# A change to a kernel

A Trainium2 kernel in Tile. Each change is traced through the code before it is run; then its result is given, and at the end why.

## The inputs

From the reference program:

~~~python
kernel_name = 'mk_sandwich_d1_jaxref_r4_343e3b'
_drawn_inputs = setup_inputs
def setup_inputs(seed: int=0):
    np.random.seed(seed)
    _w = jnp.asarray
    def _L0_attn_setup():
        import jax, jax.numpy as jnp
        import numpy as np
        H = 16
        G = 4
        THETA = 10000.0
        def _rope(x, cos, sin):
            x0 = x[..., ::2]
            x1 = x[..., 1::2]
            r0 = x0 * cos - x1 * sin
            r1 = x0 * sin + x1 * cos
            return jnp.stack([r0, r1], axis=-1).reshape(x.shape)
        key = jax.random.key(seed)
        ks = jax.random.split(key, 5)
        B, S, D = (2, 512, 256)
        return {'x': jax.random.normal(ks[0], (B, S, D), jnp.float32), 'Wq': jax.random.normal(ks[1], (D, D), jnp.float32) * 0.02, 'Wk': jax.random.normal(ks[2], (D, D // G), jnp.float32) * 0.02, 'Wv': jax.random.normal(ks[3], (D, D // G), jnp.float32) * 0.02, 'Wo': jax.random.normal(ks[4], (D, D), jnp.float32) * 0.02}
    _L0_attn_in = _L0_attn_setup()
    def _L0_ffn_setup():
        import jax, jax.numpy as jnp
        import numpy as np
        THRESH_FACTOR = 0.7
        def ternary_quantize(w):
            delta = THRESH_FACTOR * jnp.mean(jnp.abs(w))
            return jnp.where(w > delta, 1.0, jnp.where(w < -delta, -1.0, 0.0)).astype(w.dtype)
        key = jax.random.key(seed)
        k1, k2, k3 = jax.random.split(key, 3)
        B, S, D_IN, D_OUT = (8, 1024, 256, 256)
        inp = {'input': jax.random.normal(k1, (B, S, D_IN), dtype=jnp.float32), 'weight': jax.random.normal(k2, (D_OUT, D_IN), dtype=jnp.float32) * (1.0 / np.sqrt(D_IN)), 'alpha': jnp.ones((1,), dtype=jnp.float32), 'bias': jax.random.normal(k3, (D_OUT,), dtype=jnp.float32) * (1.0 / np.sqrt(D_IN))}
        return inp
    _L0_ffn_in = _L0_ffn_setup()
    _d = {'L0_attn_x': _L0_attn_in['x'], 'L0_attn_Wq': _L0_attn_in['Wq'], 'L0_attn_Wk': _L0_attn_in['Wk'], 'L0_attn_Wv': _L0_attn_in['Wv'], 'L0_attn_Wo': _L0_attn_in['Wo'], 'L0_ffn_weight': _L0_ffn_in['weight'], 'L0_ffn_alpha': _L0_ffn_in['alpha'], 'L0_ffn_bias': _L0_ffn_in['bias']}
    _x0 = _d['L0_attn_x']
    _d['L0_attn_x'] = jax.random.normal(jax.random.fold_in(jax.random.key(seed), 1), (8, 1024, 256), dtype=_x0.dtype)
    del _x0
    return _d
def setup_inputs(seed=0):
    import zlib
    import numpy as np
    out = dict(_drawn_inputs(seed))
    spreads = {}
    factors = {'L0_attn_Wq': 3.738, 'L0_attn_Wk': 3.697, 'L0_ffn_bias': 8.0}
    for name, (base, spread) in spreads.items():
        noise = np.random.default_rng([zlib.crc32(name.encode()), seed]).standard_normal(out[name].shape)
        drawn = base * np.exp(spread * noise) if base else spread * noise
        out[name] = jnp.asarray(drawn.astype(out[name].dtype))
    for name, factor in factors.items():
        out[name] = (out[name] * factor).astype(out[name].dtype)
    return out
~~~

## The kernel

This version passes the check below.

~~~python
from contextlib import ExitStack
import concourse.bass as bass
import concourse.tile as tile
from concourse import mybir
from concourse.masks import make_identity
from concourse._compat import with_exitstack
F32 = mybir.dt.float32
F32R = mybir.dt.float32r
AF = mybir.ActivationFunctionType
ALU = mybir.AluOpType
AX = mybir.AxisListType
PSUM = bass.MemoryType.PSUM
DRAM = bass.MemoryType.DRAM
P = 128
H = 16
HKV = 4
G = H // HKV
HD = 16
UT = 4
UQ = UT * P
EPS = 1e-5
THRESH_FACTOR = 0.7
@with_exitstack
def kernel_body(
    ctx: ExitStack,
    tc: tile.TileContext,
    x: bass.AP,
    w_q: bass.AP,
    w_k: bass.AP,
    w_v: bass.AP,
    w_o: bass.AP,
    ffn_w: bass.AP,
    alpha: bass.AP,
    bias: bass.AP,
    cos: bass.AP,
    sin: bass.AP,
    out: bass.AP,
):
    nc = tc.nc
    B, S, D = x.shape
    DK = HKV * HD
    ROT = D + DK
    QKV = ROT + DK
    ND = D // P
    NK = S // P
    UPB = S // UQ
    NU = B * UPB
    const = ctx.enter_context(tc.tile_pool(name="const", bufs=1))
    xp = ctx.enter_context(tc.tile_pool(name="xp", bufs=2))
    small = ctx.enter_context(tc.tile_pool(name="small", bufs=4))
    work = ctx.enter_context(tc.tile_pool(name="work", bufs=2))
    qkp = ctx.enter_context(tc.tile_pool(name="qkp", bufs=1))
    qsp = ctx.enter_context(tc.tile_pool(name="qsp", bufs=2))
    ep = ctx.enter_context(tc.tile_pool(name="ep", bufs=5))
    avp = ctx.enter_context(tc.tile_pool(name="avp", bufs=6))
    tailp = ctx.enter_context(tc.tile_pool(name="tailp", bufs=1))
    dram = ctx.enter_context(tc.tile_pool(name="dram", bufs=3, space=DRAM))
    ps_sc = ctx.enter_context(tc.tile_pool(name="ps_sc", bufs=3, space=PSUM))
    ps_av = ctx.enter_context(tc.tile_pool(name="ps_av", bufs=1, space=PSUM))
    ps_m = ctx.enter_context(tc.tile_pool(name="ps_m", bufs=1, space=PSUM))
    def load_x(u, tag, bufs):
        b, half = divmod(u, UPB)
        t = xp.tile([P, UT, D], F32, tag=tag, name=f"{tag}_{u}", bufs=bufs)
        nc.sync.dma_start(
            out=t, in_=x[b, half * UQ : (half + 1) * UQ, :].rearrange("(t p) d -> p t d", p=P)
        )
        return t
    x_sb = {0: load_x(0, "x", 2)}
    ident = const.tile([P, P], F32, name="ident")
    make_identity(nc, ident)
    ident_r = const.tile([P, P], F32R, name="ident_r")
    nc.vector.tensor_copy(ident_r, ident)
    wqkv = const.tile([P, ND, QKV], F32, name="wqkv")
    for src, lo, n in ((w_q, 0, D), (w_k, D, DK), (w_v, ROT, DK)):
        nc.scalar.dma_start(
            out=wqkv[:, :, lo : lo + n], in_=src.rearrange("(c p) n -> p c n", p=P)
        )
    cos_sb = const.tile([P, NK, ROT // 2], F32, name="cos_sb")
    sin_sb = const.tile([P, NK, ROT], F32, name="sin_sb")
    for half in range(UPB):
        ts = slice(half * UT, (half + 1) * UT)
        nc.sync.dma_start(out=cos_sb[:, ts, :], in_=cos[:, ts, :])
        nc.sync.dma_start(out=sin_sb[:, ts, :], in_=sin[:, ts, :])
        if half == 0:
            x_sb[1] = load_x(1, "x", 2)
    wo_sb = const.tile([P, ND, D], F32, name="wo_sb")
    nc.scalar.dma_start(out=wo_sb, in_=w_o.rearrange("(c p) n -> p c n", p=P))
    bias_bc = const.tile([P, D], F32, name="bias_bc")
    nc.scalar.dma_start(out=bias_bc, in_=bias.partition_broadcast(P))
    alpha_bc = const.tile([P, 1], F32, name="alpha_bc")
    nc.scalar.dma_start(out=alpha_bc, in_=alpha.partition_broadcast(P))
    mhalf = const.tile([P, UT], F32, name="mhalf")
    nc.gpsimd.memset(mhalf, -0.5)
    k_st, v_aug = [], []
    for i in range(3):
        k_st.append(const.tile([P, 2, S], F32R, name=f"k_st{i}"))
        v_aug.append(const.tile([P, NK, HKV, 32], F32, name=f"v_aug{i}"))
    def fill_constant_parts(i):
        for a in range(2):
            nc.gpsimd.memset(k_st[i][64 * a + 32 : 64 * a + 64].bitcast(F32), -1.0)
        nc.gpsimd.memset(v_aug[i], 1.0)
    spare = [True]
    def psum(shape, name, dtype=F32):
        if spare[0]:
            return ps_sc.tile(shape, dtype, tag="sc", name=name)
        return ps_m.tile(shape, dtype, tag="m", name=name)
    wt = const.tile([P, ND, D], F32R, name="wt")
    def prepare_ffn_weight():
        ones = work.tile([P, P], F32, tag="xn", name="ones")
        nc.gpsimd.memset(ones, 1.0)
        fw = tailp.tile([P, ND, D], F32, tag="a", name="fw")
        nc.scalar.dma_start(out=fw, in_=ffn_w.rearrange("(c p) d -> p c d", p=P))
        part = small.tile([P, 1], F32, tag="part", name="part")
        nc.vector.tensor_reduce(part, fw, AX.XY, ALU.add, apply_absolute_value=True)
        tot = psum([P, 1], "tot")
        nc.tensor.matmul(tot, ones, part, start=True, stop=True)
        delta = small.tile([P, 2], F32, tag="delta", name="delta")
        nc.vector.tensor_scalar(
            delta[:, 0:1], tot, 1.0 / (D * D), THRESH_FACTOR, ALU.mult, ALU.mult
        )
        nc.vector.tensor_scalar(delta[:, 1:2], delta[:, 0:1], -1.0, None, ALU.mult)
        up = tailp.tile([P, ND, D], F32, tag="xn2", name="up")
        down = tailp.tile([P, ND, D], F32, tag="x1", name="down")
        nc.vector.tensor_scalar(up, fw, delta[:, 0:1], None, ALU.is_gt)
        nc.vector.tensor_scalar(down, fw, delta[:, 1:2], None, ALU.is_lt)
        nc.vector.tensor_tensor(up, up, down, ALU.subtract)
        pt = psum([P, ND, D], "pt_w")
        for oc in range(ND):
            for dc in range(ND):
                nc.tensor.transpose(
                    pt[:, dc, oc * P : (oc + 1) * P], up[:, oc, dc * P : (dc + 1) * P], ident
                )
        nc.vector.tensor_copy(wt, pt)
    def ln_stats(mv, src, t):
        st = small.tile([P, 6], F32, tag="bnst", name="bnst")
        nc.vector.bn_stats(st, src)
        nc.vector.bn_aggr(mv[:, t, :], st)
    def ln_scales(mv):
        sc = small.tile([P, 2, UT], F32, tag="lnsc", name="lnsc")
        nc.gpsimd.tensor_scalar(sc[:, 0, :], mv[:, :, 0], -1.0, 0.0, ALU.mult, ALU.add)
        ve = small.tile([P, UT], F32, tag="lnve", name="lnve")
        nc.gpsimd.tensor_scalar(ve, mv[:, :, 1], EPS, 1.0, ALU.add, ALU.mult)
        nc.gpsimd.tensor_tensor(sc[:, 1, :], ve, mhalf, ALU.pow)
        return sc
    def ln_apply(dst, src, sc, t):
        nc.gpsimd.tensor_scalar(
            dst, src, sc[:, 0, t : t + 1], sc[:, 1, t : t + 1], ALU.add, ALU.mult
        )
    def new_mv(name):
        return small.tile([P, UT, 2], F32, tag="mv", name=name)
    def transposed(src, tag, name, split=False):
        pt = psum([P, 2, ND, P], f"pt_{name}")
        for t in range(2):
            for c in range(ND):
                nc.tensor.transpose(pt[:, t, c, :], src[:, t, c * P : (c + 1) * P], ident)
        if not split:
            dst = work.tile([P, 2, ND, P], F32, tag=tag, name=name)
            nc.scalar.copy(dst, pt)
            return dst
        hi = work.tile([P, 2, ND, P], F32R, tag=tag + "h", name=name + "h")
        lo = work.tile([P, 2, ND, P], F32R, tag=tag + "l", name=name + "l")
        nc.scalar.copy(hi, pt)
        nc.vector.tensor_tensor(lo, pt, hi.bitcast(F32), ALU.subtract)
        return hi, lo
    q_st, dq = {}, {}
    class Project:
        def __init__(self, u):
            self.u = u
            self.b, self.half = divmod(u, UPB)
            self.xt = {}
            mv = new_mv(f"mv0_{u}")
            for t in range(UT):
                ln_stats(mv, x_sb[u][:, t, :], t)
            self.sc = ln_scales(mv)
            self.rot = qkp.tile([P, UT, ROT], F32, tag="rot", name=f"rot_{u}")
            self.hi = qkp.tile([P, 3, UQ], F32R, tag="hi", name=f"hi_{u}")
            self.lo = qkp.tile([P, 3, UQ], F32R, tag="lo", name=f"lo_{u}")
        def x(self, p):
            u = self.u
            xn = work.tile([P, 2, D], F32, tag="xn", name=f"xn_{u}_{p}")
            for t in range(2):
                ln_apply(xn[:, t, :], x_sb[u][:, 2 * p + t, :], self.sc, 2 * p + t)
            self.xt[p] = transposed(xn, "xt", f"xt_{u}_{p}")
        def p(self, t):
            u, ts, xt = self.u, self.half * UT + t, self.xt[t // 2]
            pq = psum([P, QKV], f"pq_{u}_{t}")
            for c in range(ND):
                nc.tensor.matmul(
                    pq, xt[:, t % 2, c, :], wqkv[:, c, :], start=(c == 0), stop=(c == ND - 1)
                )
            t1 = work.tile([P, ROT], F32, tag="t1", name=f"t1_{u}_{t}")
            t2 = work.tile([P, ROT], F32, tag="t2", name=f"t2_{u}_{t}")
            nc.vector.tensor_tensor(
                t1.rearrange("p (i e) -> p i e", e=2),
                pq[:, :ROT].rearrange("p (i e) -> p i e", e=2),
                cos_sb[:, ts, :].unsqueeze(2).to_broadcast([P, ROT // 2, 2]),
                ALU.mult,
            )
            nc.vector.tensor_tensor(
                t2[:, 0::2], pq[:, 1:ROT:2], sin_sb[:, ts, 0::2], ALU.mult
            )
            nc.vector.tensor_tensor(
                t2[:, 1::2], pq[:, 0:ROT:2], sin_sb[:, ts, 1::2], ALU.mult
            )
            nc.scalar.copy(
                v_aug[self.b % 3][:, ts, :, 0:HD],
                pq[:, ROT:].rearrange("p (r d) -> p r d", d=HD),
            )
            nc.gpsimd.tensor_tensor(self.rot[:, t, :], t1, t2, ALU.add)
        def q(self, p):
            u = self.u
            tok = slice(2 * p * P, 2 * (p + 1) * P)
            pt = psum([P, ND, 2, P], f"ptq_{u}_{p}")
            for c in range(ND):
                for t in range(2):
                    nc.tensor.transpose(
                        pt[:, c, t, :], self.rot[:, 2 * p + t, c * P : (c + 1) * P], ident
                    )
            qt = work.tile([P, ND, 2 * P], F32, tag="qt", name=f"qt_{u}_{p}")
            nc.scalar.copy(qt, pt.rearrange("p c t k -> p c (t k)"))
            hi, lo = self.hi[:, 0:ND, tok], self.lo[:, 0:ND, tok]
            nc.gpsimd.tensor_scalar(hi, qt, 1.0, 0.0, ALU.mult, ALU.add)
            nc.gpsimd.tensor_tensor(lo, qt, hi.bitcast(F32), ALU.subtract)
        def k(self):
            u = self.u
            pt = psum([DK, UQ], f"ptk_{u}")
            for t in range(UT):
                nc.tensor.transpose(pt[:, t * P : (t + 1) * P], self.rot[:, t, D:ROT], ident)
            qt = work.tile([P, UQ], F32, tag="qt", name=f"kt_{u}")
            nc.scalar.copy(qt[:DK], pt)
            hi, lo = self.hi[:DK, ND, :], self.lo[:DK, ND, :]
            nc.gpsimd.tensor_scalar(hi, qt[:DK], 1.0, 0.0, ALU.mult, ALU.add)
            nc.gpsimd.tensor_tensor(lo, qt[:DK], hi.bitcast(F32), ALU.subtract)
            dk, dq[u] = [], []
            for i, part in enumerate((self.hi, self.lo)):
                dk.append(dram.tile([DK, UQ], F32, tag=f"dk{i}", name=f"dk{i}_{u}"))
                nc.sync.dma_start(out=dk[i], in_=part[0:DK, ND, :].bitcast(F32))
                dq[u].append(dram.tile([P, ND, UQ], F32, tag=f"dq{i}", name=f"dq{i}_{u}"))
                nc.sync.dma_start(out=dq[u][i], in_=part[:, 0:ND, :].bitcast(F32))
            keys = slice(self.half * UQ, (self.half + 1) * UQ)
            for band, i in enumerate((0, 1, 0)):
                for a in range(2):
                    rows = slice(64 * a + HD * band, 64 * a + HD * band + HD)
                    nc.sync.dma_start(
                        out=k_st[self.b % 3][rows, :, keys].bitcast(F32),
                        in_=dk[i].rearrange("(r a d) t -> a d r t", a=2, d=HD)[a],
                    )
    def stack_queries(u):
        q_st[u] = qsp.tile([P, G, 2, UQ], F32R, tag="qs", name=f"qs_{u}")
        for band, i in enumerate((0, 0, 1)):
            for a in range(2):
                rows = slice(64 * a + HD * band, 64 * a + HD * band + HD)
                nc.sync.dma_start(
                    out=q_st[u][rows].bitcast(F32),
                    in_=dq[u][i][64 * a : 64 * a + 64].rearrange("(j d) c t -> d j c t", d=HD),
                )
    mx = {}
    NROW = 3 * HD
    def max_half(n, r2):
        i, m = divmod(n, NK)
        u, j = divmod(i, G)
        ch, t = divmod(m, UT)
        ks = k_st[(u // UPB) % 3]
        if m == 0 and r2 == 0:
            mx[i] = small.tile([P, 2, UT, 2, 2], F32, tag="mx", name=f"mx_{i}")
        sc = ps_sc.tile([P, 2, 512], F32, tag="sc", name=f"sm_{i}_{m}_{r2}")
        for a in range(2):
            rows = slice(64 * a, 64 * a + NROW)
            nc.tensor.matmul(
                sc[:, a, :],
                q_st[u][rows, j, r2, t * P : (t + 1) * P],
                ks[rows, r2, ch * 512 : (ch + 1) * 512],
                start=True,
                stop=True,
            )
        nc.vector.tensor_reduce(mx[i][:, ch, t, :, r2], sc, AX.X, ALU.max)
    mhl = {}
    def shift_split(i):
        m = mx.pop(i)
        mc = small.tile([P, UT, 2, 2], F32, tag="mc", name=f"mc_{i}")
        nc.vector.tensor_tensor(mc, m[:, 0], m[:, 1], ALU.max)
        hl = mhl[i] = small.tile([P, UT, 2, 2, 2], F32R, tag="mhl", name=f"mhl_{i}")
        nc.vector.tensor_copy(hl[:, :, :, 0, :], mc)
        nc.vector.tensor_tensor(
            hl[:, :, :, 1, :], mc, hl[:, :, :, 0, :].bitcast(F32), ALU.subtract
        )
    def shift_rows(i):
        u, j = divmod(i, G)
        hl = mhl.pop(i)
        pm = psum([8, UQ], f"pm_{i}", F32R)
        for t in range(UT):
            nc.tensor.transpose(
                pm[:, t * P : (t + 1) * P],
                hl[:, t].rearrange("p a l r -> p (a l r)"),
                ident_r,
            )
        mh = work.tile([8, UQ], F32, tag="mh", name=f"mh_{i}")
        nc.scalar.copy(mh, pm.bitcast(F32))
        for a in range(2):
            for l in range(2):
                row, src = 64 * a + NROW + l, 4 * a + 2 * l
                nc.sync.dma_start(
                    out=q_st[u][row : row + 1, j, :, :].bitcast(F32), in_=mh[src : src + 2, :]
                )
    es, av_ps, av_sb = {}, {}, {}
    def exp_half(n, r2):
        i, kt = divmod(n, NK)
        u, j = divmod(i, G)
        ks = k_st[(u // UPB) % 3]
        sc = ps_sc.tile([P, 2, 512], F32, tag="sc", name=f"se_{i}_{kt}_{r2}")
        for a in range(2):
            rows = slice(64 * a, 64 * a + NROW + 2)
            nc.tensor.matmul(
                sc[:, a, :],
                ks[rows, r2, kt * P : (kt + 1) * P],
                q_st[u][rows, j, r2, :],
                start=True,
                stop=True,
            )
        e = es[n, r2] = ep.tile([P, 2, 512], F32, tag="e", name=f"e_{i}_{kt}_{r2}")
        nc.scalar.activation(e, sc, AF.Exp, scale=1.0 / D**0.5)
    def av_step(n):
        i, kt = divmod(n, NK)
        u, j = divmod(i, G)
        va = v_aug[(u // UPB) % 3]
        if kt == 0:
            av_ps[0] = ps_av.tile([P, UQ], F32, tag="av", name=f"av_{i}")
        e = [es.pop((n, r2)) for r2 in range(2)]
        for r in (1, 2, 3, 0):
            nc.tensor.matmul(
                av_ps[0][32 * r : 32 * r + 32, :],
                va[:, kt, r, :],
                e[r // 2][:, r % 2, :],
                start=(kt == 0),
                stop=(kt == NK - 1),
            )
        if kt == NK - 1:
            a = avp.tile([P, UQ], F32, tag="avsb", name=f"avsb_{i}")
            nc.scalar.copy(a, av_ps[0])
            av_sb[u, j] = a
    class Tail:
        def __init__(self, u):
            self.u = u
            self.xr = load_x(u, "xr", 1)
            self.a = tailp.tile([P, UT, D], F32, tag="a", name=f"a_{u}")
            self.mv = new_mv(f"mv1_{u}")
            self.on, self.ot, self.xs = {}, {}, {}
        def n(self, t):
            u = self.u
            pt = psum([P, G, HKV, 32], f"po_{u}_{t}")
            for j in range(G):
                nc.tensor.transpose(
                    pt[:, j].rearrange("p r d -> p (r d)"),
                    av_sb[u, j][:, t * P : (t + 1) * P],
                    ident,
                )
            rec = small.tile([P, G, HKV], F32, tag="rec", name=f"rec_{u}_{t}")
            nc.vector.reciprocal(rec, pt[:, :, :, HD])
            if t % 2 == 0:
                self.on[t // 2] = work.tile([P, 2, D], F32, tag="on", name=f"on_{u}_{t}")
            nc.vector.tensor_tensor(
                self.on[t // 2][:, t % 2, :].rearrange("p (r j d) -> p j r d", r=HKV, d=HD),
                pt[:, :, :, 0:HD],
                rec.unsqueeze(3).to_broadcast([P, G, HKV, HD]),
                ALU.mult,
            )
        def o(self, p):
            self.ot[p] = transposed(self.on[p], "ot", f"ot_{self.u}_{p}")
        def w(self, p):
            pa = psum([P, 2, D], f"pa_{self.u}_{p}")
            for t in range(2):
                for c in range(ND):
                    nc.tensor.matmul(
                        pa[:, t, :],
                        self.ot[p][:, t, c, :],
                        wo_sb[:, c, :],
                        start=(c == 0),
                        stop=(c == ND - 1),
                    )
            nc.scalar.copy(self.a[:, 2 * p : 2 * p + 2, :], pa)
            for t in range(2 * p, 2 * p + 2):
                ln_stats(self.mv, self.a[:, t, :], t)
            if p == 1:
                self.middle()
        def middle(self):
            u, a = self.u, self.a
            sc = ln_scales(self.mv)
            x1 = self.x1 = tailp.tile([P, UT, D], F32, tag="x1", name=f"x1_{u}")
            mv = new_mv(f"mv2_{u}")
            for t in range(UT):
                ln_apply(a[:, t, :], a[:, t, :], sc, t)
                nc.gpsimd.tensor_tensor(x1[:, t, :], a[:, t, :], self.xr[:, t, :], ALU.add)
                ln_stats(mv, x1[:, t, :], t)
            sc = ln_scales(mv)
            self.xn2 = tailp.tile([P, UT, D], F32, tag="xn2", name=f"xn2_{u}")
            for t in range(UT):
                ln_apply(self.xn2[:, t, :], x1[:, t, :], sc, t)
            self.ff = tailp.tile([P, UT, D], F32, tag="a", name=f"f_{u}")
            self.mv = new_mv(f"mv3_{u}")
        def x(self, p):
            self.xs[p] = transposed(
                self.xn2[:, 2 * p : 2 * p + 2, :], "xt2", f"xt2_{self.u}_{p}", split=True
            )
        def f(self, p):
            pf = psum([P, 2, D], f"pf_{self.u}_{p}")
            for t in range(2):
                for i in range(2 * ND):
                    nc.tensor.matmul(
                        pf[:, t, :],
                        self.xs[p][i // ND][:, t, i % ND, :],
                        wt[:, i % ND, :],
                        start=(i == 0),
                        stop=(i == 2 * ND - 1),
                    )
            f = self.ff[:, 2 * p : 2 * p + 2, :]
            nc.vector.scalar_tensor_tensor(
                f, pf, alpha_bc, bias_bc.unsqueeze(1).to_broadcast([P, 2, D]), ALU.mult, ALU.add
            )
            for t in range(2 * p, 2 * p + 2):
                ln_stats(self.mv, self.ff[:, t, :], t)
            if p == 1:
                self.end()
        def end(self):
            b, half = divmod(self.u, UPB)
            sc = ln_scales(self.mv)
            for t in range(UT):
                ln_apply(self.ff[:, t, :], self.ff[:, t, :], sc, t)
                nc.gpsimd.tensor_tensor(
                    self.x1[:, t, :], self.x1[:, t, :], self.ff[:, t, :], ALU.add
                )
            nc.sync.dma_start(
                out=out[b, half * UQ : (half + 1) * UQ, :].rearrange("(t p) d -> p t d", p=P),
                in_=self.x1,
            )
    LEAD = 12
    SPU = G * NK
    NSTEP = NU * SPU
    todo = {}
    def at(step, f, *args):
        todo.setdefault(max(step, -LEAD), []).append((f, args))
    projects, tails = {}, {}
    def begin_project(u):
        projects[u] = Project(u)
    def begin_tail(u):
        tails[u] = Tail(u)
    def part(of, u, name, *args):
        getattr(of[u], name)(*args)
    def load(u):
        x_sb[u] = load_x(u, "x", 2)
    P_PARTS = (("x", 0), ("x", 1), ("p", 0), ("p", 1), ("q", 0), ("p", 2), ("p", 3), ("q", 1), ("k",))
    T_PARTS = (
        (0, "n", 0), (2, "n", 1), (3, "o", 0), (5, "n", 2), (6, "w", 0), (8, "n", 3),
        (9, "o", 1), (11, "w", 1), (18, "x", 0), (20, "x", 1), (22, "f", 0), (24, "f", 1),
    )
    for u in range(2, NU):
        start = SPU * u - LEAD - 4 - 2 * SPU
        at(start - 8, load, u)
        at(start - 1, begin_project, u)
        for k, (name, *args) in enumerate(P_PARTS):
            at(start + 1 + (k * SPU) // len(P_PARTS), part, projects, u, name, *args)
        at(SPU * (u - 1) + 1, stack_queries, u)
    for u in range(NU - 1):
        start = SPU * (u + 1) + 2
        at(start - 1, begin_tail, u)
        for k, name, *args in T_PARTS:
            at(start + k, part, tails, u, name, *args)
    with tc.manual_schedule(engines={mybir.EngineType.PE}):
        begin_project(0)
        fill_constant_parts(0)
        begin_project(1)
        for u in range(2):
            for name, *args in P_PARTS:
                part(projects, u, name, *args)
            stack_queries(u)
        prepare_ffn_weight()
        fill_constant_parts(1)
        fill_constant_parts(2)
        spare[0] = False
        for n in range(-LEAD, NSTEP + 1):
            for r2 in range(2):
                if 0 <= n < NSTEP:
                    exp_half(n, r2)
                if n + LEAD < NSTEP:
                    max_half(n + LEAD, r2)
                if r2 == 0 and n > 0:
                    av_step(n - 1)
            if n + LEAD < NSTEP and (n + LEAD) % NK == NK - 1:
                shift_split((n + LEAD) // NK)
            if NK <= n + LEAD <= NSTEP and (n + LEAD) % NK == 0:
                shift_rows((n + LEAD) // NK - 1)
            for f, args in todo.pop(n, ()):
                f(*args)
        spare[0] = True
        begin_tail(NU - 1)
        for _, name, *args in T_PARTS:
            part(tails, NU - 1, name, *args)
def _tables(S, D, DK):
    import numpy as np
    inv = np.float32(1.0) / np.float32(10000.0) ** (
        np.arange(0, D, 2, dtype=np.float32) / np.float32(D)
    )
    ang = np.arange(S, dtype=np.float32)[:, None] * inv[None, :]
    ang = np.concatenate([ang] + [ang[:, : HD // 2]] * (DK // HD), axis=1)
    c, s = np.cos(ang), np.sin(ang)
    sin = np.stack([-s, s], axis=-1).reshape(S, D + DK)
    return [
        np.ascontiguousarray(a.reshape(S // P, P, -1).transpose(1, 0, 2)).astype(np.float32)
        for a in (c, sin)
    ]
_INS = [
    "L0_attn_x",
    "L0_attn_Wq",
    "L0_attn_Wk",
    "L0_attn_Wv",
    "L0_attn_Wo",
    "L0_ffn_weight",
    "L0_ffn_alpha",
    "L0_ffn_bias",
]
def kernel(**inputs):
    import numpy as np
    import concourse.bacc as bacc
    from concourse.bass_utils import run_bass_kernel_spmd
    nc = bacc.Bacc("TRN2", target_bir_lowering=False, num_devices=1)
    given = {name: np.ascontiguousarray(inputs[name]) for name in _INS}
    shape = given["L0_attn_x"].shape
    cos, sin = _tables(shape[1], shape[2], given["L0_attn_Wk"].shape[1])
    given["rope_cos"], given["rope_sin"] = cos, sin
    arrays, args = {}, []
    for name, a in given.items():
        arrays[f"in_{name}"] = a
        args.append(
            nc.dram_tensor(
                f"in_{name}", a.shape, mybir.dt.from_np(a.dtype), kind="ExternalInput"
            ).ap()
        )
    args.append(nc.dram_tensor("out_x", shape, F32, kind="ExternalOutput").ap())
    with tile.TileContext(nc, schedule_with_timeline_sim=True) as tc:
        kernel_body(tc, *args)
    r = run_bass_kernel_spmd(nc, [arrays], core_ids=[0])
    return r.results[0]["out_x"]
~~~

## The check

Each version is built for the chip and then run in the instruction-level simulator with its race detector on. The run must end, and the outputs must be finite and agree with the reference within bounds. A version can fail by a data race, a semaphore race, a deadlock, NaN or inf, wrong values, a read of memory that it has not written, or a refusal by the build. The simulator fills memory that was never written with NaN and refuses most reads of bytes that still belong to an earlier tile. Tile gives a tile its slot at its first write; tiles of one tag take their slots in the order in which the code first writes them, while other ready work may be reordered; a deadlock over slots is found when the kernel is built.

## Change 1, to the kernel above

~~~diff
--- before.py
+++ after.py
@@ -50,14 +50,13 @@
     small = ctx.enter_context(tc.tile_pool(name="small", bufs=4))
     work = ctx.enter_context(tc.tile_pool(name="work", bufs=2))
     qkp = ctx.enter_context(tc.tile_pool(name="qkp", bufs=1))
-    qsp = ctx.enter_context(tc.tile_pool(name="qsp", bufs=2))
     ep = ctx.enter_context(tc.tile_pool(name="ep", bufs=5))
     avp = ctx.enter_context(tc.tile_pool(name="avp", bufs=6))
     tailp = ctx.enter_context(tc.tile_pool(name="tailp", bufs=1))
     dram = ctx.enter_context(tc.tile_pool(name="dram", bufs=3, space=DRAM))
-    ps_sc = ctx.enter_context(tc.tile_pool(name="ps_sc", bufs=3, space=PSUM))
+    ps_mx = ctx.enter_context(tc.tile_pool(name="ps_mx", bufs=2, space=PSUM))
+    ps_e = ctx.enter_context(tc.tile_pool(name="ps_e", bufs=3, space=PSUM))
     ps_av = ctx.enter_context(tc.tile_pool(name="ps_av", bufs=1, space=PSUM))
-    ps_m = ctx.enter_context(tc.tile_pool(name="ps_m", bufs=1, space=PSUM))
     def load_x(u, tag, bufs):
         b, half = divmod(u, UPB)
         t = xp.tile([P, UT, D], F32, tag=tag, name=f"{tag}_{u}", bufs=bufs)
@@ -91,7 +90,11 @@
     nc.scalar.dma_start(out=alpha_bc, in_=alpha.partition_broadcast(P))
     mhalf = const.tile([P, UT], F32, name="mhalf")
     nc.gpsimd.memset(mhalf, -0.5)
-    k_st, v_aug = [], []
+    k_st, v_aug, q_st = [], [], []
+    for i in range(2):
+        q_st.append(const.tile([P, G, 2, UQ], F32R, name=f"q_st{i}"))
+        for a in range(2):
+            nc.vector.memset(q_st[i][64 * a + 32 : 64 * a + 64].bitcast(F32), 0.0)
     for i in range(3):
         k_st.append(const.tile([P, 2, S], F32R, name=f"k_st{i}"))
         v_aug.append(const.tile([P, NK, HKV, 32], F32, name=f"v_aug{i}"))
@@ -99,11 +102,13 @@
         for a in range(2):
             nc.gpsimd.memset(k_st[i][64 * a + 32 : 64 * a + 64].bitcast(F32), -1.0)
         nc.gpsimd.memset(v_aug[i], 1.0)
-    spare = [True]
+    spare = [1]
     def psum(shape, name, dtype=F32):
         if spare[0]:
-            return ps_sc.tile(shape, dtype, tag="sc", name=name)
-        return ps_m.tile(shape, dtype, tag="m", name=name)
+            spare[0] += 1
+            if spare[0] % 5 < 2:
+                return ps_mx.tile(shape, dtype, tag="sm", name=name)
+        return ps_e.tile(shape, dtype, tag="se", name=name)
     wt = const.tile([P, ND, D], F32R, name="wt")
     def prepare_ffn_weight():
         ones = work.tile([P, P], F32, tag="xn", name="ones")
@@ -148,21 +153,22 @@
         )
     def new_mv(name):
         return small.tile([P, UT, 2], F32, tag="mv", name=name)
-    def transposed(src, tag, name, split=False):
-        pt = psum([P, 2, ND, P], f"pt_{name}")
+    def transposed(src, tag, name):
+        pt = psum([P, 2, ND, P], f"pt_{name}", src.dtype)
         for t in range(2):
             for c in range(ND):
-                nc.tensor.transpose(pt[:, t, c, :], src[:, t, c * P : (c + 1) * P], ident)
-        if not split:
-            dst = work.tile([P, 2, ND, P], F32, tag=tag, name=name)
-            nc.scalar.copy(dst, pt)
-            return dst
-        hi = work.tile([P, 2, ND, P], F32R, tag=tag + "h", name=name + "h")
-        lo = work.tile([P, 2, ND, P], F32R, tag=tag + "l", name=name + "l")
-        nc.scalar.copy(hi, pt)
-        nc.vector.tensor_tensor(lo, pt, hi.bitcast(F32), ALU.subtract)
-        return hi, lo
-    q_st, dq = {}, {}
+                nc.tensor.transpose(
+                    pt[:, t, c, :],
+                    src[:, t, c * P : (c + 1) * P],
+                    ident if src.dtype == F32 else ident_r,
+                )
+        dst = work.tile([P, 2, ND, P], src.dtype, tag=tag, name=name)
+        nc.scalar.copy(dst, pt if src.dtype == F32 else pt.bitcast(F32))
+        return dst
+    def split(hi, lo, src):
+        nc.gpsimd.tensor_scalar(hi, src, 1.0, 0.0, ALU.mult, ALU.add)
+        nc.gpsimd.tensor_tensor(lo, src, hi.bitcast(F32), ALU.subtract)
+    dq = {}
     class Project:
         def __init__(self, u):
             self.u = u
@@ -171,16 +177,15 @@
             mv = new_mv(f"mv0_{u}")
             for t in range(UT):
                 ln_stats(mv, x_sb[u][:, t, :], t)
-            self.sc = ln_scales(mv)
+            sc = ln_scales(mv)
+            self.xn = qkp.tile([P, UT, D], F32, tag="xn", name=f"xn_{u}")
+            for t in range(UT):
+                ln_apply(self.xn[:, t, :], x_sb[u][:, t, :], sc, t)
             self.rot = qkp.tile([P, UT, ROT], F32, tag="rot", name=f"rot_{u}")
             self.hi = qkp.tile([P, 3, UQ], F32R, tag="hi", name=f"hi_{u}")
             self.lo = qkp.tile([P, 3, UQ], F32R, tag="lo", name=f"lo_{u}")
         def x(self, p):
-            u = self.u
-            xn = work.tile([P, 2, D], F32, tag="xn", name=f"xn_{u}_{p}")
-            for t in range(2):
-                ln_apply(xn[:, t, :], x_sb[u][:, 2 * p + t, :], self.sc, 2 * p + t)
-            self.xt[p] = transposed(xn, "xt", f"xt_{u}_{p}")
+            self.xt[p] = transposed(self.xn[:, 2 * p : 2 * p + 2, :], "xt", f"xt_{self.u}_{p}")
         def p(self, t):
             u, ts, xt = self.u, self.half * UT + t, self.xt[t // 2]
             pq = psum([P, QKV], f"pq_{u}_{t}")
@@ -188,25 +193,23 @@
                 nc.tensor.matmul(
                     pq, xt[:, t % 2, c, :], wqkv[:, c, :], start=(c == 0), stop=(c == ND - 1)
                 )
-            t1 = work.tile([P, ROT], F32, tag="t1", name=f"t1_{u}_{t}")
-            t2 = work.tile([P, ROT], F32, tag="t2", name=f"t2_{u}_{t}")
-            nc.vector.tensor_tensor(
-                t1.rearrange("p (i e) -> p i e", e=2),
-                pq[:, :ROT].rearrange("p (i e) -> p i e", e=2),
-                cos_sb[:, ts, :].unsqueeze(2).to_broadcast([P, ROT // 2, 2]),
-                ALU.mult,
-            )
-            nc.vector.tensor_tensor(
-                t2[:, 0::2], pq[:, 1:ROT:2], sin_sb[:, ts, 0::2], ALU.mult
-            )
-            nc.vector.tensor_tensor(
-                t2[:, 1::2], pq[:, 0:ROT:2], sin_sb[:, ts, 1::2], ALU.mult
-            )
             nc.scalar.copy(
                 v_aug[self.b % 3][:, ts, :, 0:HD],
                 pq[:, ROT:].rearrange("p (r d) -> p r d", d=HD),
             )
-            nc.gpsimd.tensor_tensor(self.rot[:, t, :], t1, t2, ALU.add)
+            qk = work.tile([P, ROT], F32, tag="qk", name=f"qk_{u}_{t}")
+            nc.scalar.copy(qk, pq[:, :ROT])
+            rot = self.rot[:, t, :]
+            nc.gpsimd.tensor_tensor(
+                rot.rearrange("p (i e) -> p i e", e=2),
+                qk.rearrange("p (i e) -> p i e", e=2),
+                cos_sb[:, ts, :].unsqueeze(2).to_broadcast([P, ROT // 2, 2]),
+                ALU.mult,
+            )
+            t2 = work.tile([P, ROT], F32, tag="t2", name=f"t2_{u}_{t}")
+            nc.gpsimd.tensor_tensor(t2[:, 0::2], qk[:, 1::2], sin_sb[:, ts, 0::2], ALU.mult)
+            nc.gpsimd.tensor_tensor(t2[:, 1::2], qk[:, 0::2], sin_sb[:, ts, 1::2], ALU.mult)
+            nc.gpsimd.tensor_tensor(rot, rot, t2, ALU.add)
         def q(self, p):
             u = self.u
             tok = slice(2 * p * P, 2 * (p + 1) * P)
@@ -218,9 +221,7 @@
                     )
             qt = work.tile([P, ND, 2 * P], F32, tag="qt", name=f"qt_{u}_{p}")
             nc.scalar.copy(qt, pt.rearrange("p c t k -> p c (t k)"))
-            hi, lo = self.hi[:, 0:ND, tok], self.lo[:, 0:ND, tok]
-            nc.gpsimd.tensor_scalar(hi, qt, 1.0, 0.0, ALU.mult, ALU.add)
-            nc.gpsimd.tensor_tensor(lo, qt, hi.bitcast(F32), ALU.subtract)
+            split(self.hi[:, 0:ND, tok], self.lo[:, 0:ND, tok], qt)
         def k(self):
             u = self.u
             pt = psum([DK, UQ], f"ptk_{u}")
@@ -228,9 +229,7 @@
                 nc.tensor.transpose(pt[:, t * P : (t + 1) * P], self.rot[:, t, D:ROT], ident)
             qt = work.tile([P, UQ], F32, tag="qt", name=f"kt_{u}")
             nc.scalar.copy(qt[:DK], pt)
-            hi, lo = self.hi[:DK, ND, :], self.lo[:DK, ND, :]
-            nc.gpsimd.tensor_scalar(hi, qt[:DK], 1.0, 0.0, ALU.mult, ALU.add)
-            nc.gpsimd.tensor_tensor(lo, qt[:DK], hi.bitcast(F32), ALU.subtract)
+            split(self.hi[:DK, ND, :], self.lo[:DK, ND, :], qt[:DK])
             dk, dq[u] = [], []
             for i, part in enumerate((self.hi, self.lo)):
                 dk.append(dram.tile([DK, UQ], F32, tag=f"dk{i}", name=f"dk{i}_{u}"))
@@ -246,12 +245,11 @@
                         in_=dk[i].rearrange("(r a d) t -> a d r t", a=2, d=HD)[a],
                     )
     def stack_queries(u):
-        q_st[u] = qsp.tile([P, G, 2, UQ], F32R, tag="qs", name=f"qs_{u}")
         for band, i in enumerate((0, 0, 1)):
             for a in range(2):
                 rows = slice(64 * a + HD * band, 64 * a + HD * band + HD)
                 nc.sync.dma_start(
-                    out=q_st[u][rows].bitcast(F32),
+                    out=q_st[u % 2][rows].bitcast(F32),
                     in_=dq[u][i][64 * a : 64 * a + 64].rearrange("(j d) c t -> d j c t", d=HD),
                 )
     mx = {}
@@ -263,12 +261,12 @@
         ks = k_st[(u // UPB) % 3]
         if m == 0 and r2 == 0:
             mx[i] = small.tile([P, 2, UT, 2, 2], F32, tag="mx", name=f"mx_{i}")
-        sc = ps_sc.tile([P, 2, 512], F32, tag="sc", name=f"sm_{i}_{m}_{r2}")
+        sc = ps_mx.tile([P, 2, 512], F32, tag="sm", name=f"sm_{i}_{m}_{r2}")
         for a in range(2):
             rows = slice(64 * a, 64 * a + NROW)
             nc.tensor.matmul(
                 sc[:, a, :],
-                q_st[u][rows, j, r2, t * P : (t + 1) * P],
+                q_st[u % 2][rows, j, r2, t * P : (t + 1) * P],
                 ks[rows, r2, ch * 512 : (ch + 1) * 512],
                 start=True,
                 stop=True,
@@ -300,25 +298,25 @@
             for l in range(2):
                 row, src = 64 * a + NROW + l, 4 * a + 2 * l
                 nc.sync.dma_start(
-                    out=q_st[u][row : row + 1, j, :, :].bitcast(F32), in_=mh[src : src + 2, :]
+                    out=q_st[u % 2][row : row + 1, j, :, :].bitcast(F32), in_=mh[src : src + 2, :]
                 )
     es, av_ps, av_sb = {}, {}, {}
     def exp_half(n, r2):
         i, kt = divmod(n, NK)
         u, j = divmod(i, G)
         ks = k_st[(u // UPB) % 3]
-        sc = ps_sc.tile([P, 2, 512], F32, tag="sc", name=f"se_{i}_{kt}_{r2}")
+        e = es[n, r2] = ep.tile([P, 2, 512], F32, tag="e", name=f"e_{i}_{kt}_{r2}")
         for a in range(2):
-            rows = slice(64 * a, 64 * a + NROW + 2)
+            rows = slice(64 * a, 64 * a + 64)
+            sc = ps_e.tile([P, 512], F32, tag="se", name=f"se_{i}_{kt}_{r2}_{a}")
             nc.tensor.matmul(
-                sc[:, a, :],
+                sc,
                 ks[rows, r2, kt * P : (kt + 1) * P],
-                q_st[u][rows, j, r2, :],
+                q_st[u % 2][rows, j, r2, :],
                 start=True,
                 stop=True,
             )
-        e = es[n, r2] = ep.tile([P, 2, 512], F32, tag="e", name=f"e_{i}_{kt}_{r2}")
-        nc.scalar.activation(e, sc, AF.Exp, scale=1.0 / D**0.5)
+            nc.scalar.activation(e[:, a, :], sc, AF.Exp, scale=1.0 / D**0.5)
     def av_step(n):
         i, kt = divmod(n, NK)
         u, j = divmod(i, G)
@@ -392,29 +390,34 @@
                 nc.gpsimd.tensor_tensor(x1[:, t, :], a[:, t, :], self.xr[:, t, :], ALU.add)
                 ln_stats(mv, x1[:, t, :], t)
             sc = ln_scales(mv)
-            self.xn2 = tailp.tile([P, UT, D], F32, tag="xn2", name=f"xn2_{u}")
+            xn = tailp.tile([P, UT, D], F32, tag="xn2", name=f"xn2_{u}")
+            self.hi = tailp.tile([P, UT, D], F32R, tag="xh2", name=f"xh2_{u}")
+            self.lo = tailp.tile([P, UT, D], F32R, tag="xl2", name=f"xl2_{u}")
             for t in range(UT):
-                ln_apply(self.xn2[:, t, :], x1[:, t, :], sc, t)
+                ln_apply(xn[:, t, :], x1[:, t, :], sc, t)
+                if t % 2:
+                    ts = slice(t - 1, t + 1)
+                    split(self.hi[:, ts, :], self.lo[:, ts, :], xn[:, ts, :])
             self.ff = tailp.tile([P, UT, D], F32, tag="a", name=f"f_{u}")
             self.mv = new_mv(f"mv3_{u}")
-        def x(self, p):
-            self.xs[p] = transposed(
-                self.xn2[:, 2 * p : 2 * p + 2, :], "xt2", f"xt2_{self.u}_{p}", split=True
-            )
+        def x(self, p, l):
+            src = (self.hi, self.lo)[l][:, 2 * p : 2 * p + 2, :]
+            self.xs[p, l] = transposed(src, f"xt2{l}", f"xt2{l}_{self.u}_{p}")
         def f(self, p):
             pf = psum([P, 2, D], f"pf_{self.u}_{p}")
             for t in range(2):
                 for i in range(2 * ND):
                     nc.tensor.matmul(
                         pf[:, t, :],
-                        self.xs[p][i // ND][:, t, i % ND, :],
+                        self.xs[p, i // ND][:, t, i % ND, :],
                         wt[:, i % ND, :],
                         start=(i == 0),
                         stop=(i == 2 * ND - 1),
                     )
             f = self.ff[:, 2 * p : 2 * p + 2, :]
-            nc.vector.scalar_tensor_tensor(
-                f, pf, alpha_bc, bias_bc.unsqueeze(1).to_broadcast([P, 2, D]), ALU.mult, ALU.add
+            nc.scalar.activation(f, pf, AF.Identity, scale=alpha_bc)
+            nc.gpsimd.tensor_tensor(
+                f, f, bias_bc.unsqueeze(1).to_broadcast([P, 2, D]), ALU.add
             )
             for t in range(2 * p, 2 * p + 2):
                 ln_stats(self.mv, self.ff[:, t, :], t)
@@ -450,12 +453,13 @@
     P_PARTS = (("x", 0), ("x", 1), ("p", 0), ("p", 1), ("q", 0), ("p", 2), ("p", 3), ("q", 1), ("k",))
     T_PARTS = (
         (0, "n", 0), (2, "n", 1), (3, "o", 0), (5, "n", 2), (6, "w", 0), (8, "n", 3),
-        (9, "o", 1), (11, "w", 1), (18, "x", 0), (20, "x", 1), (22, "f", 0), (24, "f", 1),
+        (9, "o", 1), (11, "w", 1), (20, "x", 0, 0), (22, "x", 0, 1), (24, "x", 1, 0),
+        (26, "x", 1, 1), (28, "f", 0), (31, "f", 1),
     )
     for u in range(2, NU):
         start = SPU * u - LEAD - 4 - 2 * SPU
-        at(start - 8, load, u)
-        at(start - 1, begin_project, u)
+        at(start - 16, load, u)
+        at(start - 6, begin_project, u)
         for k, (name, *args) in enumerate(P_PARTS):
             at(start + 1 + (k * SPU) // len(P_PARTS), part, projects, u, name, *args)
         at(SPU * (u - 1) + 1, stack_queries, u)
@@ -475,7 +479,7 @@
         prepare_ffn_weight()
         fill_constant_parts(1)
         fill_constant_parts(2)
-        spare[0] = False
+        spare[0] = 0
         for n in range(-LEAD, NSTEP + 1):
             for r2 in range(2):
                 if 0 <= n < NSTEP:
@@ -490,7 +494,7 @@
                 shift_rows((n + LEAD) // NK - 1)
             for f, args in todo.pop(n, ()):
                 f(*args)
-        spare[0] = True
+        spare[0] = 1
         begin_tail(NU - 1)
         for _, name, *args in T_PARTS:
             part(tails, NU - 1, name, *args)
~~~

### Trace

1. The diff, hunk by hunk.
   - Pools: `qsp`, `ps_sc` and `ps_m` go. `ps_mx` (2 slots) and `ps_e` (3 slots) come.
   - `q_st`: two `const` tiles [P,4,2,512] F32R, with partitions 32..63 and 96..127 memset to 0 on VectorE.
   - `psum()`: a counter spreads prologue and epilogue tiles over tags `sm` and `se`; in the main loop all go to `se`.
   - `transposed`: takes its dtype from `src` and loses the split. `split` becomes a helper on GpSimd.
   - `Project`: all of `xn` is written in `__init__` to a new `qkp` tile [P,4,256]. RoPE moves to GpSimd through `qk`.
   - `stack_queries`, `max_half`, `shift_rows`: use `q_st[u % 2]`.
   - `exp_half`: one-bank tiles, K = 64 rows, two activations.
   - `Tail`: new `xh2` and `xl2` tiles, `x(p, l)`, and an affine on ScalarE plus GpSimd.
   - `T_PARTS`: offsets now reach 31. Load and begin of projects move earlier.

2. PSUM banks. `ps_mx` [P,2,512] F32 is 4096 bytes, two banks, times 2 = 4. `ps_e` holds at most 2048 bytes (`pf`, `pt`, `pm`), one bank times 3 = 3. `ps_av` takes 1. That makes 8 of 8, so it fits.

3. Do the extra 14 contraction rows in `exp_half` change the sum? `rows = slice(64 * a, 64 * a + 64)` reads q rows 50..63. These are written only by the memset 0.0, and the k rows there hold -1.0 from `fill_constant_parts`. Each product is -0, so nothing changes. Rows 48 and 49 come from `shift_rows` as before.

4. Can `q_st[u % 2]` be overwritten while unit u-2 is in use? `stack_queries(u)` runs at step 32(u-1)+1. The last exp of unit u-2 is traced at n = 32(u-1)-1, earlier. The first max of unit u is at 32u-12, later. The write is on a tracked tile, so the dependency is drawn from the access history. Closed.

5. `xn_1` in the prologue. `begin_project(1)` writes tag `xn` (`qkp`, one slot) in code before `part(projects, 0, "x", ...)` reads `xn_0`. Is that a cycle? The readers of `xn_0` are PE transposes that need `xn_0`, `ident` and a PSUM slot. GpSimd's other ready work may go ahead of the blocked `xn_1` write. After x(0) and x(1) of unit 0 the slot frees. No cycle shows.

6. Exp path slots. `es` holds (n-1,0), (n-1,1) and (n,0) when `av_step(n-1)` pops two, so five `e` slots are enough. Each `se` tile is freed by its own activation or copy.

7. Operands. RoPE on GpSimd reads `qk`, `cos_sb` and `sin_sb`, all in SBUF; `qk` is copied from `pq` by ScalarE first. `qk[:, 1::2]` and `sin_sb[:, ts, 0::2]` both have 160 elements. The result x·cos + swapped·sin is the same. `nc.scalar.activation(f, pf, AF.Identity, scale=alpha_bc)` takes a [P,1] pointer scale, which the Trainium skill's ScalarE page allows; the bias is added afterwards from SBUF. The F32R transposes use `ident_r` and an F32R output, as `shift_rows` does.

8. SBUF space: several tiles are new, so the total is formed, in bytes per partition.
   - `const`: ident 512, ident_r 512, wqkv 3072, cos 5120, sin 10240, wo 2048, bias 1024, alpha and mhalf about 64, k_st 24576, v_aug 12288, wt 2048, q_st 32768. Sum about 94272.
   - `xp`: 2·4096 + 4096 = 12288. Running 106560.
   - `small`: about 500 per slot, times 4, about 2000. Running about 108560.
   - `work`, two slots of xn 512 (`ones`), xt 2048, qk 1280, t2 1280, qt 2048, mh 2048, on 2048, ot 2048, xt20 2048, xt21 2048: 17408·2 = 34816. Running 143376.
   - `qkp`: xn 4096, rot 5120, hi 6144, lo 6144 = 21504. Running 164880.
   - `ep`: 5·4096 = 20480. Running 185360.
   - `avp`: 6·2048 = 12288. Running 197648.
   - `tailp`: a, xn2, x1, xh2 and xl2 at 4096 each = 20480. Total about 218128.

9. Against the limit. The Trainium skill's SBUF page gives 224 KiB active less 16 KiB of descriptor scratch on trn2, about 208 KiB = 212992 bytes. The total is about 5100 bytes over, and padding of the small tiles only adds to it. The same sum for the passing code: `work` 18944·2 = 37888 (+3072), `qkp` 17408 (-4096), `tailp` 12288 (-8192), and `qsp` 32768 in place of the const q tiles. That gives about 208912, which fits with about 4 KB left and so agrees with its passing. The change adds 4096 + 8192 - 3072 = 9216 bytes, more than was left. Even with `small` at zero the total is about 216128, still over.

10. `T_PARTS` timing. For `u in range(NU - 1)`, the start is 32(u+1)+2. First tail, u = 0: start 34, f(1) at 65, the step at which `begin_tail(1)` stands. f(1) was appended first, so `end()` precedes it. Middle, u = 7: start 258, f(1) at 289, run. Last, u = 14: start 482, and f(1) at 482+31 = 513.

11. Is step 513 reached? NU = 8·2 = 16, NSTEP = 512, and `for n in range(-LEAD, NSTEP + 1)` ends at n = 512. `todo.pop(n, ())` is the only place that drains `todo`. So `f(1)` of unit 14, and with it `end()`, is never traced. The rows `out[7, 0:512, :]` are never written. Formerly the largest offset was 24, giving 506. If the build went through, the output would hold its fill, NaN.

12. Project timing: `begin_project(u)` at start-6 falls before `k` of u-1 at that unit's start+29. `hi`, `lo` and `rot` get their slots at first write, and `xn_{u-1}` was last read at its start+4. No fault there.

13. Weighing. Two faults stand, both independent of the schedule. The space overflow is met first, when pools are placed during the build. The dropped step 513 would show only in the output, as NaN in the first half of batch 7. The forecast is a build refusal for lack of SBUF. The remaining doubt is the exact usable limit; were it looser, the unwritten output would still fail the version.

Verdict before the run: the build refuses it (chance of passing: 2 in 100).

### Result

The version was refused by the build.

~~~text
ValueError: Not enough space for pool "tailp" with 20 kb per partition, max_allocated=0 in MemoryType.SB. There was 14.53125 kb per partition left
  Pool allocated at kernel.py:55
  line 543, in kernel: kernel_body(tc, *args)
~~~

## Trying a fix

Steps 8 and 9 found it: `tailp` needs 20 kb per partition and 14.53125 kb is left, so 5.46875 kb is missing. `xt20` and `xt21` can share the idle `ot` and `on` slots. Steps 10 and 11 name the unreached `f(1)`, mended too.

~~~diff
--- before.py
+++ after.py
@@ -403,5 +403,5 @@
         def x(self, p, l):
             src = (self.hi, self.lo)[l][:, 2 * p : 2 * p + 2, :]
-            self.xs[p, l] = transposed(src, f"xt2{l}", f"xt2{l}_{self.u}_{p}")
+            self.xs[p, l] = transposed(src, ("ot", "on")[l], f"xt2{l}_{self.u}_{p}")
         def f(self, p):
             pf = psum([P, 2, D], f"pf_{self.u}_{p}")
@@ -455,5 +455,5 @@
         (0, "n", 0), (2, "n", 1), (3, "o", 0), (5, "n", 2), (6, "w", 0), (8, "n", 3),
         (9, "o", 1), (11, "w", 1), (20, "x", 0, 0), (22, "x", 0, 1), (24, "x", 1, 0),
-        (26, "x", 1, 1), (28, "f", 0), (31, "f", 1),
+        (26, "x", 1, 1), (28, "f", 0), (30, "f", 1),
     )
     for u in range(2, NU):
~~~

Dropping two tags of 2048 bytes in two slots frees 8 kb, leaving 22.53125 kb for the 20 kb pool. Sharing brings new slot waits, but `o` and `w` read the old tiles before `x` needs their slots, and `f` precedes the next tail's `n`, so the fixed PE order closes no cycle. Offset 30 puts the last `f(1)` at 512, which the loop runs. A numeric or schedule fault hidden so far remains possible. Chance of passing: 84 in 100.

The patched version passed the check.

The pass confirms that the 8 kb freed closes the shortfall and that the shared slots deadlock nowhere; no run tested the offset 30 alone, and the patched version was not run on a chip. The patch cures the fault. It gives up separate slots, so transposed halves wait for `on` and `ot` readers. Sharing one tag frees only 4096 bytes; four slots for `ep` in place of five would free another 4096 and so cover the rest of the 5600, untested.

## Why change 1 failed

Rule: all SBUF pools open at the same time must together fit the partition, each counted as slots times the bytes of its tags. The limit comes from the Trainium skill's SBUF page. The change adds 9216 bytes by step 9 and the message shows 5600 too many, so the version before it had 3616 bytes free.

The second fault has its own rule: an entry in `todo` is traced only if its step lies inside the loop that drains it. The former largest offset, 24, kept it there.

On a chip. The build refuses this version, so no program exists and nothing reaches a chip.

The trace in hindsight. The forecast of the build refusal was right. Steps 8 and 9 decided it. Their excess of about 5100 bytes compares with 5600 in the message. Padding the tiles of `small` to 32 bytes gives 2304 instead of 2000 and explains 304 of the gap; 160 bytes have no printed source.

The result settles the doubt about the usable limit. The second fault, steps 10 and 11, holds by the loop bound: 482 + 31 = 513, while n ends at 512. Its NaN outcome was not run. The last sentence of step 6 is false for the `po` tiles, which in the main loop also take tag `se`: their last reader is the `tensor_tensor` on VectorE, not an activation or a copy. The count of slots does not change by it. Step 5 leaned on unseen scheduling; the patched version keeps that prologue and passed.

To carry over. When a change adds or enlarges SBUF tiles, tags or slots, add up every pool open at the same time as slots times the bytes of each tag, padding included, and compare with the usable size. When it stretches offsets in a step schedule, check the last unit's largest step against the loop that drains it.
